# A change to a kernel

A Trainium2 kernel in raw Bass. Each change is traced through the code before it is run; then its result is given, and at the end why.

## The inputs

From the reference program:

~~~python
kernel_name = 'mk_early_fusion_d1_tok_img768_r4_7f7ecd'
~~~

The reference program's inputs, by name, type and shape:

~~~text
x: float32 [16, 3, 224, 224]
txt: float32 [16, 512, 192]
L0_tok_W: float32 [192, 768]
L0_tok_b: float32 [192]
L0_attn_W_in: float32 [192, 902]
L0_attn_conv_w: float32 [512, 4]
L0_attn_conv_b: float32 [512]
L0_attn_dt_bias: float32 [6]
L0_attn_A_log: float32 [6]
L0_attn_D: float32 [6]
L0_attn_norm_w: float32 [384]
L0_attn_W_out: float32 [384, 192]
L0_ffn_Ws: float32 [192, 9]
L0_ffn_bs: float32 [9]
L0_ffn_W1: float32 [9, 192, 768]
L0_ffn_b1: float32 [9, 768]
L0_ffn_W2: float32 [9, 768, 192]
L0_ffn_b2: float32 [9, 192]
~~~

## The kernel

This version passes the check below. Parts that the changes do not touch are left out, as marked.

~~~python
import numpy as np
from contextlib import ExitStack
import concourse.bass as bass
from concourse import mybir
TIMES = 16
N_PATCH = 196
N_TEXT = 512
POSITIONS = N_PATCH + N_TEXT
D = 192
DK0 = 128
DK1 = D - DK0
P = 128
POS_TILE = P // TIMES
GT = 3
GROUPS = -(-POSITIONS // (POS_TILE * GT))
TILES = GROUPS * GT
TOKENS = POSITIONS * TIMES
ROWS = TILES * P
D_INNER = 384
HEADS = 6
HEADDIM = 64
D_STATE = 64
PIX = 768
EXPERTS = 9
D_FF = 768
FCH = D_FF // P
SLOT_TILES = TOKENS // P + EXPERTS
# ... lines 28 to 30 left out
X_SCALE = 2.0 ** 10
PK = 2 * D
E_ROWS = DK1 + 2
class Group:
    def __init__(self, j, r, cycle=2):
        self.j, self.r, self.cycle = j, r, cycle
        self.par = r % 2
    @property
    def n(self):
        return self.j * self.cycle + self.r
    def shift(self, d):
        q = self.r + d
        return Group(self.j + q // self.cycle, q % self.cycle, self.cycle)
# ... lines 44 to 49 left out
class Chain:
    def __init__(self, eng, sem, n, per):
        self.eng, self.sem, self.n, self.per, self.k = eng, sem, n, per, 0
    def step(self, ins):
        self.k += 1
        ins.then_inc(self.sem, 1)
    def sync(self):
        at_least(self.eng, self.sem, self.n * self.per + self.k)
    def link(self, ins):
        self.step(ins)
        self.sync()
    def done(self):
        assert self.k == self.per, (self.k, self.per)
def build_kernel(nc, x, txt, tok_W, tok_b, W_in, conv_w, conv_b, dt_bias, A_log, D_skip, norm_w, W_out,
                 Ws, bs, W1, b1, W2, b2, out):
    f32, bf16, f16, i32 = mybir.dt.float32, mybir.dt.bfloat16, mybir.dt.float16, mybir.dt.int32
    ALU, ACT, AX = mybir.AluOpType, mybir.ActivationFunctionType, mybir.AxisListType
    h_rows = nc.dram_tensor("h_rows", (ROWS, D), f32).ap()
# ... lines 68 to 71 left out
    with ctx:
# ... lines 73 to 83 left out
        ones = sb("ones", [P, P])
# ... lines 85 to 92 left out
        magnitude, magnitude_all, bits, scale, inverse = [sb(n, [P, 4]) for n in
                                                          ("magnitude", "magnitude_all", "bits", "scale", "inverse")]
        inv_h, inv_out, g_scale, neg_inv_out, inv_logit, inv_in, inv_in2 = [
            sb(n, [P, 1]) for n in ("inv_h", "inv_out", "g_scale", "neg_inv_out", "inv_logit", "inv_in", "inv_in2")]
        sizes, sizes2 = sb("sizes", [P, EXPERTS + 1]), sb("sizes2", [P, EXPERTS + 1])
        g_scale_row = sb("g_scale_row", [2, P], f16)
# ... lines 99 to 116 left out
        b1_in, b1_hi, b1_lo = sb("b1_in", [P, B1C]), sb("b1_hi", [P, B1C], f16), sb("b1_lo", [P, B1C], f16)
        B2P = EXPERTS * D // B2R
        b2_in, b2_hi, b2_lo = sb("b2_in", [B2P, B2R]), sb("b2_hi", [B2P, B2R], f16), sb("b2_lo", [B2P, B2R], f16)
        HALF = 8 * 224
        RB = 2 * 3 * 14
        ET = N_PATCH // 2
# ... lines 123 to 137 left out
        arena = sb("arena", [P, ARENA])
        stage = arena[:, 0:STAGE]
        XTW = RB * 14
        XT = [[arena[:, STAGE + (2 * r + u) * XTW:STAGE + (2 * r + u + 1) * XTW] for u in range(2)] for r in range(2)]
        patch_WT = arena[:, STAGE + 4 * XTW:STAGE + 4 * XTW + 6 * D].rearrange("p (c i d) -> p c i d", c=3, i=2)
        class Area:
            def __init__(self, at=0):
                self.at = at
            def take(self, size, parts=P):
                a = arena[0:parts, self.at:self.at + size]
                self.at += size
                assert self.at <= ARENA, self.at
# ... lines 150 to 165 stand in the diff
        n32 = k3(ar.take(GT * D), D)
        nAC = ar.take(GT * P).bitcast(f16).rearrange("p (a k t) -> p a k t", a=2, k=GT)
        nD = ar.take(GT * P // 2).bitcast(f16).rearrange("p (k t) -> p k t", k=GT)
        nE = ar.take(GT * P // 2).bitcast(f16).rearrange("p (k t) -> p k t", k=GT)
        decay_in = ar.take(GT * HEADS * TIMES)
        decay = ar.take(GT * HEADS * TIMES)
        G_m = k3(ar.take(GT * P), P)
        M_all = ar.take(GT * HEADS * P).rearrange("p (k h t) -> p k h t", k=GT, h=HEADS)
# ... lines 174 to 203 left out
        seg0, count, before, total_e, tiles_e, tile_end, slot0 = [rt.take(EXPERTS) for _ in range(7)]
# ... lines 205 to 208 left out
        SL = SLOT_TILES
        sums, = [rt.take(2 * SL)]
        row_f, empty, time_f, past = rt.take(SL), rt.take(SL), rt.take(SL), rt.take(SL * EXPERTS).rearrange("p (i e) -> p i e", e=EXPERTS)
# ... lines 212 to 230 left out
        ps = ctx.enter_context(nc.psum_tensor("ps", [P, 8, 512], f32))
# ... lines 232 to 236 left out
        ld_b = sem("ld_b")
        mx_v = sem("mx_v")
        mx_done = sem("mx_done")
        sc_v = sem("sc_v")
        sc_g = sem("sc_g")
        cv_hi = sem("cv_hi")
        cv_lo = sem("cv_lo")
        bias_v = sem("bias_v")
        ld_pix = sems("ld_pix", 2)
        txt_copied = sem("txt_copied")
        pad_zeroed = sem("pad_zeroed")
# ... lines 248 to 255 left out
        pix_ev_a = sem("pix_ev_a")
        pix_ev_v = sem("pix_ev_v")
        emb_mm = sem("emb_mm")
        emb_v = sem("emb_v")
        st_emb = sems("st_emb", 2)
# ... lines 261 to 324 left out
        two_mm = sem("two_mm")
        mix_c = sem("mix_c")
        mix_done = sem("mix_done")
        block = ctx.enter_context(nc.Block())
# ... lines 329 to 335 stand in the diff
        MX_FIRST, MX_V = 8, 13
        SC_ROUTER, SC_ALL = 18, 29
        DT_LINKS = 9 + LOG1P_TERMS - 1
        RT_COUNT, RT_SLOT = 16, 35
        SM_LINKS = 8
        WP_BANKS = ((0, 5), (5, 5), (10, 4))
        T2_BANK = (2, 3, 4)
        Y_BANK = (7, 6, 7)
        O_BANK, O_COL = (1, 1, 0), (0, D, 0)
        def pix_move(group, u, q, w0, nw_):
            src = ps[:, 1 + 3 * u + q, 0:nw_ * RB].rearrange("p (w r) -> p w r", r=RB)
            dst = XT[group.par][u].rearrange("p (r w) -> p w r", w=14)[:, w0:w0 + nw_]
            return dst, src
        def valid(group, total=GROUPS):
            n = group.n
            return not isinstance(n, int) or 0 <= n < total
        LOOP0, LOOP1 = 6, 28
        SLOT_LOOP0, SLOT_LOOP1 = 4, 92
        def pipeline(eng, step, first=-1, loop0=LOOP0, loop1=LOOP1, last=GROUPS + 3, cycle=2):
            for n in range(first, loop0):
                step(Group(n // cycle, n % cycle, cycle))
            with eng.Fori(loop0 // cycle, loop1 // cycle) as j:
                for r in range(cycle):
# ... lines 359 to 365 stand in the diff
                between()
# ... lines 367 to 375 stand in the diff
            pipeline(eng, step, -2, SLOT_LOOP0, SLOT_LOOP1, SLOT_TILES + 1, 4)
        def slot_valid(group):
            return valid(group, SLOT_TILES)
        def form_M(eng, k):
            g = G_m[:, k, :].rearrange("p (n j) -> p n j", j=TIMES).unsqueeze(1).to_broadcast([P, HEADS, POS_TILE, TIMES])
            d = decay.rearrange("p (k h j) -> p k h j", k=GT, h=HEADS)[:, k].unsqueeze(2).to_broadcast([P, HEADS, POS_TILE, TIMES])
            return eng.tensor_tensor(M_all[:, k].rearrange("p h (n j) -> p h n j", j=TIMES), g, d, ALU.mult)
        @block.sync
        def _(sp):
            sp.dma_start(patch_W, tok_W.rearrange("(a p) k -> p a k", a=2)).then_inc(ld_pw, 16)
            sp.dma_start(pix[0], x_blocks[0:RB, 0:HALF]).then_inc(ld_pix[0], 16)
            sp.dma_start(pix[1], x_blocks[0:RB, HALF:2 * HALF]).then_inc(ld_pix[1], 16)
            def load_pix(group):
                for u in range(2):
# ... lines 390 to 393 left out
                    sp.dma_start(pix[u], x_blocks[bass.ds(row0, RB), u * HALF:(u + 1) * HALF]).then_inc(ld_pix[u], 16)
            def load_stage(e):
                one = lambda ap: ap[bass.ds(e, 1)].rearrange("a p f -> p (a f)") if len(ap.shape) == 3 else ap[bass.ds(e, 1)]
                sp.dma_start(stage[:, 0:D_FF], one(W1[:, 0:DK0, :])).then_inc(ld_stage, 16)
                for i in range(2):
                    sp.dma_start(stage[i * DK1:(i + 1) * DK1, D_FF:2 * D_FF], one(W1[:, DK0:D, :])).then_inc(ld_stage, 16)
# ... lines 400 to 403 left out
            def patch_step(s):
# ... lines 405 to 407 left out
                if valid(prv, 8):
                    for b in range(2):
                        entry = prv.n * 2 + b
                        if not isinstance(entry, int):
                            entry = sp.snap(entry)
                        at_least(sp, emb_v, 2 * prv.n + b + 1)
                        sp.dma_start(emb_rows[:, bass.ds(entry, 1)], hp[b].unsqueeze(1)).then_inc(st_emb[b], 16)
                e = s.shift(1).n
                if not isinstance(e, int):
# ... lines 417 to 427 stand in the diff
                    row0 = sp.snap(row0)
                return dst, row0, s
            def load_h(group):
                dst, row0, s = load_rows(h_in[group.par], group, ld_h)
                at_least(sp, x32_done, group.n - 1)
                sp.dma_start(dst, h_rows[bass.ds(row0, GT * P), :].rearrange("(k p) d -> p k d", p=P)).then_inc(ld_h[group.par], 16)
            def load_res(group):
                dst, row0, s = load_rows(rows[group.par][:, :, D:2 * D], group, ld_res)
                at_least(sp, st_rows[group.par], 16 * group.j)
                sp.dma_start(dst, h_rows[bass.ds(row0, GT * P), :].rearrange("(k p) d -> p k d", p=P)).then_inc(ld_res[group.par], 16)
            def store_rows(group):
# ... lines 439 to 442 left out
                sp.dma_start(ffn_rows[bass.ds(row0, GT * P), :].rearrange("(k p) d -> p k d", p=P), rows[group.par]).then_inc(st_rows[group.par], 16)
            def step(group):
                if valid(group.shift(2)):
                    load_h(group.shift(2))
                if valid(group.shift(-3)):
                    store_rows(group.shift(-3))
                if valid(group.shift(-1)):
                    load_res(group.shift(-1))
                e = split_of(group)
                if e is not None:
                    if e + 1 < EXPERTS:
                        sp.wait_ge(cv_hi, e + 1)
                        sp.wait_ge(cv_lo, e + 1)
                        load_stage(e + 1)
                if e == 1:
                    sp.wait_ge(bias_v, 4)
                    for r, (one, two) in enumerate(((b1_hi, b2_hi), (b1_lo, b2_lo))):
                        sp.dma_start(b1_rows[r].rearrange("(p c) -> p c", c=B1C), one[:, :]).then_inc(st_b, 16)
                        sp.dma_start(b2_rows[r].rearrange("(p c) -> p c", c=B2R), two[:, :]).then_inc(st_b, 16)
# ... lines 462 to 468 stand in the diff
        @block.gpsimd
        def _(pool):
            pool.memset(zeros, 0.0).then_inc(prep_g, 1)
            pool.memset(ident[:, :], 0.0).then_inc(prep_g, 1)
# ... lines 473 to 480 left out
            pool.dma_start(h_rows[TOKENS:ROWS, :].rearrange("(p a) d -> p (a d)", p=96),
                           zeros[0:96, :]).then_inc(pad_zeroed, 16)
            blocks = [[-TIMES, POS_TILE], [0, TIMES]]
            up_blocks = [[TIMES, POS_TILE], [0, TIMES]]
            pool.affine_select(out=later[:, :], in_=later[:, :], compare_op=ALU.is_gt, fill=0.0, base=0,
# ... lines 486 to 488 left out
            pool.wait_ge(prep_g, 9)
            pool.affine_select(out=later[:, :], in_=later[:, :], compare_op=ALU.is_ge, fill=0.0, base=TIMES - 1,
                               pattern=up_blocks, channel_multiplier=-1).then_inc(prep_g, 1)
            pool.affine_select(out=causal[:, :], in_=causal[:, :], compare_op=ALU.is_ge, fill=0.0, base=0,
# ... lines 493 to 506 stand in the diff
                settle(pool, settled_g)
                neg, shift, mean = {id(rs1): (neg1, shift1, mv1), id(rs2): (neg2, shift2, mv2), id(rsy): (None, None, None)}[id(dst)]
                tmp = {id(rs1): var1, id(rs2): var2, id(rsy): ms}[id(dst)]
                ch.link(pool.tensor_scalar(tmp, src, scale / times ** 2, EPS / times ** 2, ALU.mult, ALU.add))
# ... lines 511 to 520 left out
            def step(group):
                nxt, prv, pp = group.shift(1), group.shift(-1), group.shift(-2)
                if valid(prv):
                    at_least(pool, dec_done, prv.n + 1)
                    at_least(pool, Gm_done, prv.n + 1)
                    at_least(pool, y_mm, 3 * prv.n)
                    form_M(pool, 1).then_inc(M_g, 1)
                if valid(nxt):
                    at_least(pool, x32_done, nxt.n)
                if valid(nxt):
                    power(mv1.rearrange("p (k s) -> p s k", s=2)[:, 1, :], rs1, ln1_p, nxt, 1.0, ln1_c, 6 * (nxt.n + 1), X_SCALE)
                if valid(prv):
                    form_M(pool, 2).then_inc(M_g, 1)
                if valid(nxt):
                    at_least(pool, xhi_done, nxt.n + 1)
                    lo_parts(xn_h, xn32).then_inc(xlo_done, 1)
                if valid(pp):
                    at_least(pool, n32_done, pp.n)
                if valid(pp):
                    power(mv2.rearrange("p (k s) -> p s k", s=2)[:, 1, :], rs2, ln2_p, pp, 1.0, ln2_c, 6 * (pp.n + 1), X_SCALE)
                if valid(pp):
                    at_least(pool, nhi_done, pp.n + 1)
                    lo_parts(rows_h[pp.par], n32).then_inc(nlo_done, 1)
                if valid(prv):
                    power(ssq, rsy, rsy_c, prv, 1.0 / D_INNER, sq_done, 3 * (prv.n + 1))
                if valid(group):
                    at_least(pool, silu_done, 4 * group.n + 3)
                    at_least(pool, y1_done, 3 * group.n)
                    for k in range(GT):
                        ins = pool.tensor_tensor(
                            xD[:, k, :].rearrange("p (h e) -> p h e", h=HEADS),
# ... lines 552 to 557 stand in the diff
            pool.iota(iota_q, [[1, P]], base=0, channel_multiplier=0, allow_small_or_imprecise_dtypes=True).then_inc(rt_g, 1)
            pool.iota(iota_i, [[1, SL]], base=0, channel_multiplier=0, allow_small_or_imprecise_dtypes=True).then_inc(rt_g, 1)
            pool.iota(iota_i16, [[1, SL]], base=0, channel_multiplier=0, allow_small_or_imprecise_dtypes=True).then_inc(rt_g, 1)
            pool.iota(row_p1, [[1, 1]], base=1, channel_multiplier=1, allow_small_or_imprecise_dtypes=True).then_inc(rt_g, 1)
            pool.memset(earlier_rows[:, :], 1.0).then_inc(rt_g, 1)
            pool.wait_ge(rt_g, 5)
            pool.affine_select(out=earlier_rows[:, :], in_=earlier_rows[:, :], compare_op=ALU.is_gt, fill=0.0, base=0,
# ... lines 565 to 575 left out
            def scatter(t):
# ... lines 577 to 582 left out
                pool.indirect_dma_start(out_rows, bass.IndirectOffsetOnAxis(ap=ids_out[:, t.r:t.r + 1], axis=0),
                                        mixed[t.par], None,
                                        bounds_check=TOKENS - 1, oob_is_err=False).then_inc(f_out[t.r], 16)
# ... lines 586 to 592 left out
        def _(act):
# ... lines 594 to 608 left out
                act.dma_start(ws_in[i * DK1:(i + 1) * DK1, EXPERTS:2 * EXPERTS], Ws[DK0:D, :]).then_inc(ld_w, 16)
            act.dma_start(bs_in[:, :], bs.rearrange("(a c) -> a c", a=1)).then_inc(ld_w, 16)
            act.dma_start(nw, norm_w.rearrange("(c p) -> p c", p=P), allow_slow_non_contiguous=True).then_inc(ld_w, 16)
            act.dma_start(b1_in[:, :], b1.rearrange("e f -> (e f)").rearrange("(p c) -> p c", c=B1C)).then_inc(ld_b, 16)
            act.dma_start(b2_in[:, :], b2.rearrange("e f -> (e f)").rearrange("(p c) -> p c", c=B2R)).then_inc(ld_b, 16)
# ... lines 614 to 619 stand in the diff
                    act.dma_start(WsE[DK1 + r:DK1 + r + 1, :], bs_h[:, r * EXPERTS:(r + 1) * EXPERTS]).then_inc(ld_w, 16)
            def patch_step(s):
                if valid(s, 8):
# ... lines 623 to 630 stand in the diff
                def tanh(q):
                    if not valid(group):
                        return
                    at_least(act, proj_mm, 4 * group.n + q + 1)
# ... lines 635 to 639 left out
                    if q < 3:
                        act.activation(zs[par][:, q, :], ps[:, b, 0:384], ACT.Tanh, scale=inv_in[:, 0:1])
                        act.activation(xs[par][:, q, :], ps[:, b + 1, 0:384], ACT.Tanh, scale=inv_in[:, 0:1]).then_inc(th_done, 1)
                    else:
                        act.activation(Bs[par], ps[0:D_STATE, b, 0:384], ACT.Tanh, scale=inv_in[0:D_STATE, 0:1])
                        act.activation(Cs[par], ps[0:D_STATE, b + 1, 0:384], ACT.Tanh, scale=inv_in[0:D_STATE, 0:1]).then_inc(th_done, 1)
# ... lines 646 to 653 left out
                def move_y(k):
# ... lines 655 to 659 left out
                    act.activation(yT[:, k, :], ps[:, T2_BANK[k], 0:384], ACT.Copy).then_inc(t2_ev, 1)
                def move_split(AC, DD, E, sem_):
                    act.activation(AC, ps[:, 0, 0:384].bitcast(f16).rearrange("p (a k t) -> p a k t", a=2, k=GT), ACT.Copy).then_inc(sem_, 1)
                    src = ps[:, 1, 0:192].bitcast(f16).rearrange("p (k t) -> p k t", k=GT)
                    act.activation(DD, src, ACT.Copy).then_inc(sem_, 1)
                    act.activation(E[0:DK1], src[0:DK1], ACT.Copy).then_inc(sem_, 1)
# ... lines 666 to 670 left out
                if valid(prv):
# ... lines 672 to 674 left out
                    act.activation(decay, ps[:, 6, 0:GT * HEADS * TIMES], ACT.Exp).then_inc(E_done, 1)
                tanh(1)
                square(0)
                if valid(nxt):
# ... lines 679 to 681 left out
                    for k in range(GT):
                        last = act.activation(xn32[:, k, :], h_in[nxt.par][:, k, :], ACT.Identity, scale=rs1[:, k:k + 1], bias=shift1[:, k:k + 1])
                    last.then_inc(x32_done, 1)
                    at_least(act, x32_done, nxt.n + 1)
                    act.activation(xn_h[:, :, 0:D], xn32, ACT.Copy).then_inc(xhi_done, 1)
                if valid(p3):
                    at_least(act, lg_read, p3.n + 1)
                    act.activation(le_, ld_, ACT.Exp, scale=inv_logit[:, 0:1]).then_inc(sm_exp, 1)
# ... lines 690 to 700 left out
                if valid(pp):
                    at_least(act, ln2_p, 4 * (pp.n + 1))
                    at_least(act, nlo_done, pp.n)
                    for k in range(GT):
                        last = act.activation(n32[:, k, :], rows[pp.par][:, k, D:2 * D], ACT.Identity, scale=rs2[:, k:k + 1], bias=shift2[:, k:k + 1])
                    last.then_inc(n32_done, 1)
                    at_least(act, n32_done, pp.n + 1)
                    act.activation(rows_h[pp.par][:, :, 0:D], n32, ACT.Copy).then_inc(nhi_done, 1)
# ... lines 709 to 712 left out
                if e is not None:
                    act.wait_ge(ld_stage, 64 * (EXPERTS + e + 1))
                    act.wait_ge(sc_v, SC_ALL)
                    act.activation(W1A[:, e, :], stage[:, 0:D_FF], ACT.Identity, scale=scale[:, 2:3])
                    act.activation(W1D[:, e, :], stage[:, D_FF:2 * D_FF], ACT.Identity, scale=scale[:, 2:3])
                    act.activation(W2hi[:, e].rearrange("p c d -> p (c d)"), stage[:, 2 * D_FF:STAGE], ACT.Identity, scale=scale[:, 3:4]).then_inc(cv_hi, 1)
            pipeline(act, step)
            act.wait_ge(rt_g, 4)
            with act.Fori(0, TILES // HOT) as j:
# ... lines 722 to 724 left out
                act.activation(at_i[:, ks, 1, :], at_i[:, ks, 1, :], ACT.Identity, scale=row_p1).then_inc(hot_p, 1)
            act.wait_ge(rt_slots, 1)
            act.activation(sums, ps[:, 0, 0:2 * SL], ACT.Copy).then_inc(rt_a, 1)
            def slot_step(t):
                if slot_valid(t):
                    at_least(act, hid_mm, t.n + 1)
                    for i, bank in enumerate((3, 1)):
                        at_least(act, lo_done[i], t.n)
                        act.activation(g32[i].rearrange("p (b f) -> p b f", b=2), ps[:, bank:bank + 2, 0:384], ACT.Gelu, scale=inv_h[:, 0:1]).then_inc(gelu_done[i], 1)
                        at_least(act, gelu_done[i], t.n + 1)
                        at_least(act, two_mm, t.n - 1)
                        act.activation(g_hi[i][t.par], g32[i], ACT.Identity, scale=g_scale[:, 0:1]).then_inc(hi_done[i], 1)
            slot_pipeline(act, slot_step)
        @block.vector
        def _(dve):
            def cut(group):
                for u in range(2):
                    at_least(dve, ld_pix[u], 16 * (group.n + 1))
                    at_least(dve, pix_T, 2 * group.n + u - 1)
                    dve.tensor_copy(pix_by_patch[u].rearrange("p (w i j) -> p w i j", i=8, j=16),
                                    pix[u].rearrange("p (i w j) -> p w i j", i=8, j=16)).then_inc(pix_cut, 1)
                    if not isinstance(group.n, int) or group.n > 0:
                        move_pixels(group.shift(-1), u)
# ... lines 748 to 756 stand in the diff
            for n, bank in enumerate((0, 7, 4)):
                dve.tensor_copy(patch_WT[:, n], ps[:, bank, 0:2 * D].rearrange("p (i d) -> p i d", i=2)).then_inc(prep_v, 1)
            ch.k = 3
            def set_scales(cols, links):
                c = Chain(dve, sc_v, 0, 0)
                c.k = links
                c.link(dve.tensor_scalar(magnitude_all[:, cols], magnitude_all[:, cols], 2.0 ** -20, 2.0 ** 60, ALU.max, ALU.min))
                c.link(dve.tensor_scalar(bits[:, cols].bitcast(i32), magnitude_all[:, cols].bitcast(i32), 0x7f800000, None, ALU.bitwise_and))
                c.step(dve.tensor_scalar(scale[:, cols].bitcast(i32), bits[:, cols].bitcast(i32), -1.0, float(268 << 23), ALU.mult, ALU.add))
                c.link(dve.tensor_scalar(inverse[:, cols], bits[:, cols], 2.0 ** -14, None, ALU.mult))
                return c
            def between():
# ... lines 769 to 785 left out
                mx = Chain(dve, mx_v, 0, 0)
                def largest(dst, src):
                    return dve.tensor_reduce(dst, src, AX.X, ALU.max, apply_absolute_value=True)
                mx.step(largest(magnitude[:, 0:1], ws_in[:, :]))
                mx.step(largest(sizes[:, 0:1], Wa))
                mx.step(largest(sizes[:, 1:2], Wb))
                mx.step(dve.memset(sizes[:, 2:4], 0.0))
                mx.sync()
                mx.step(largest(sizes[0:1, 2:3], in_bias))
                mx.link(largest(sizes[0:1, 3:4], bs_in[:, :]))
# ... lines 796 to 801 stand in the diff
                sc.step(dve.tensor_scalar(inv_logit[:, :], inverse[:, 0:1], 1.0 / X_SCALE, None, ALU.mult))
                sc.link(dve.tensor_scalar(inv_in[:, :], inverse[:, 1:2], 1.0 / X_SCALE, None, ALU.mult))
                sc.link(dve.tensor_tensor(inv_in2[:, :], inv_in[:, :], inv_in[:, :], ALU.mult))
                sc.step(dve.tensor_scalar(causal_s[:, :], causal[:, :], inv_in2[:, :], None, ALU.mult))
                for src_a, src_b, bias, bias_hl, by, (A, B, DD, E) in (
# ... lines 807 to 813 left out
                    dve.scalar_tensor_tensor(bias_hl[1], bias, by[0:1], bias_hl[0], ALU.mult, ALU.subtract).then_inc(bias_v, 1)
                assert sc.k == SC_ROUTER, sc.k
            def patch_step(s):
# ... lines 817 to 822 left out
                if valid(prv, 8):
                    if not valid(prv.shift(-1)):
                        dve.wait_ge(ld_tb, 16)
                    for b in range(2):
                        at_least(dve, emb_mm, 2 * prv.n + b + 1)
                        at_least(dve, st_emb[b], 16 * prv.n)
                        dve.tensor_tensor(hp[b], ps[0:ET, 7 * b, 0:2 * D].rearrange("p (f d) -> p f d", f=2),
                                          tok_b_bc[0:ET, :].unsqueeze(1).to_broadcast([ET, 2, D]), ALU.add).then_inc(emb_v, 1)
# ... lines 831 to 863 stand in the diff
                e3 = lambda t: t.rearrange("p (k e) -> p k e", k=GT)
                bc = lambda t: t.unsqueeze(2).to_broadcast([P, GT, EXPERTS])
                cd = Chain(dve, dt_c, group.n, DT_LINKS)
                def silu(q):
# ... lines 868 to 871 left out
                    if q < 3:
# ... lines 873 to 877 left out
                        dve.scalar_tensor_tensor(xs[par][:, q, :], xs[par][:, q, :], 1.0, ps[:, b + 1, 0:384], ALU.add, ALU.mult).then_inc(silu_done, 1)
                    else:
                        dve.scalar_tensor_tensor(Bs[par], Bs[par], 1.0, ps[0:D_STATE, b, 0:384], ALU.add, ALU.mult)
                        dve.scalar_tensor_tensor(Cs[par], Cs[par], 1.0, ps[0:D_STATE, b + 1, 0:384], ALU.add, ALU.mult).then_inc(silu_done, 1)
                def y_tile(k):
# ... lines 883 to 889 left out
                    dve.tensor_tensor(y[:, k, :], ps[:, Y_BANK[k], 0:384], xD[:, k, :], ALU.add).then_inc(y1_done, 1)
                    at_least(dve, y1_done, 3 * prv.n + k + 1)
                    dve.scalar_tensor_tensor(y[:, k, :], y[:, k, :], inv_in2[:, 0:1], zs[prv.par][:, k, :], ALU.mult, ALU.mult).then_inc(y2_done, 1)
# ... lines 893 to 902 left out
                if valid(prv):
                    at_least(dve, E_done, prv.n + 1)
                    dve.tensor_tensor(decay.rearrange("p (s j) -> p s j", j=TIMES), decay.rearrange("p (s j) -> p s j", j=TIMES),
                                      dts.unsqueeze(2).to_broadcast([P, SH, TIMES]), ALU.mult).then_inc(dec_done, 1)
# ... lines 907 to 924 left out
                if valid(pp):
                    at_least(dve, rsy_c, 2 * (pp.n + 1))
                    at_least(dve, ld_res[pp.par], 16 * (pp.j + 1))
                    for k in range(GT):
                        at_least(dve, o_mm, 3 * pp.n + max(k + 1, 2))
                        dve.scalar_tensor_tensor(rows[pp.par][:, k, D:2 * D], ps[:, O_BANK[k], O_COL[k]:O_COL[k] + D], rsy[:, k:k + 1],
                                                 rows[pp.par][:, k, D:2 * D], ALU.mult, ALU.add).then_inc(h2_done, 1)
                if valid(p3):
                    cs.sync()
                    dve.tensor_tensor(e3(ld_), lg, bc(lmax), ALU.subtract).then_inc(lg_read, 1)
# ... lines 935 to 990 left out
                if sm_on:
                    cs.sync()
                    cs.done()
                    dve.scalar_tensor_tensor(rows[p3.par][:, :, 2 * D:ROW_W].rearrange("p k a -> p (k a)"), r_now, 0.5, pmax,
                                             ALU.is_gt, ALU.mult).then_inc(row_done, 1)
                if dt_on:
# ... lines 997 to 1007 left out
                    dve.tensor_tensor(decay_in.rearrange("p (s j) -> p s j", j=TIMES),
                                      a_.unsqueeze(2).to_broadcast([P, SH, TIMES]),
                                      causal16[:, :].unsqueeze(1).to_broadcast([P, SH, TIMES]), ALU.mult).then_inc(dec_in_done, 1)
                if valid(group):
                    at_least(dve, G_mm, group.n + 1)
                    at_least(dve, M_v, group.n)
# ... lines 1014 to 1019 stand in the diff
                    s1, s2 = scale[:, 2:3], scale[:, 3:4]
                    dve.scalar_tensor_tensor(W1B[:, e, :], stage[:, 0:D_FF], s1, W1A[:, e, :], ALU.mult, ALU.subtract)
                    dve.scalar_tensor_tensor(W1E[0:DK1, e, :], stage[0:DK1, D_FF:2 * D_FF], s1[0:DK1], W1D[0:DK1, e, :], ALU.mult, ALU.subtract)
                    dve.scalar_tensor_tensor(W2lo[:, e].rearrange("p c d -> p (c d)"), stage[:, 2 * D_FF:STAGE], s2,
                                             W2hi[:, e].rearrange("p c d -> p (c d)"), ALU.mult, ALU.subtract).then_inc(cv_lo, 1)
# ... lines 1025 to 1065 left out
            with dve.Fori(0, TILES // HOT) as j:
                k0 = dve.snap(j * HOT)
                ks = bass.ds(k0, HOT)
                dve.tensor_tensor(at_i[:, ks, 1, :], iota_i16.unsqueeze(1).to_broadcast([P, HOT, SL]),
                                  slot_i[:, ks].unsqueeze(2).to_broadcast([P, HOT, SL]), ALU.is_equal).then_inc(hot_i, 1)
# ... lines 1071 to 1073 left out
                dve.tensor_tensor(at_i[:, ks, 0, :], at_i[:, ks, 1, :], iota_i16[:, ks].unsqueeze(2).to_broadcast([P, HOT, SL]), ALU.mult).then_inc(hot_k, 1)
# ... lines 1075 to 1080 left out
            rc.link(dve.tensor_scalar(empty, sums[:, SL:2 * SL], 0.5, float(ROWS), ALU.is_lt, ALU.mult))
            rc.link(dve.scalar_tensor_tensor(row_f, sums[:, 0:SL], float(P), sums[:, SL:2 * SL], ALU.mult, ALU.add))
            rc.link(dve.scalar_tensor_tensor(row_f, row_f, -1.0, empty, ALU.add, ALU.add))
            rc.link(dve.tensor_copy(row_ids, row_f))
            rc.link(dve.tensor_scalar(row_tmp, row_ids, TIMES - 1, None, ALU.bitwise_and))
# ... lines 1086 to 1091 stand in the diff
            for b in range(2):
                last = dve.memset(fE[b][DK1:E_ROWS, :], X_SCALE)
            last.then_inc(rt_done, 1)
            def slot_step(t):
                nxt, prv = t.shift(1), t.shift(-1)
# ... lines 1097 to 1102 left out
                if slot_valid(prv):
# ... lines 1104 to 1115 left out
                    dve.scalar_tensor_tensor(mixed[prv.par], o[:, D:2 * D], wo, mixed[prv.par], ALU.mult, ALU.add).then_inc(mix_done, 1)
                if slot_valid(t):
                    for i in range(2):
                        at_least(dve, hi_done[i], t.n + 1)
                        at_least(dve, two_mm, t.n - 1)
                        dve.scalar_tensor_tensor(g_lo[i][t.par], g32[i], g_scale[:, 0:1], g_hi[i][t.par], ALU.mult, ALU.subtract).then_inc(lo_done[i], 1)
            slot_pipeline(dve, slot_step)
        @block.tensor
        def _(pe):
# ... lines 1125 to 1127 left out
            for c, bank in enumerate((0, 7, 4)):
                for i in range(2):
                    for a in range(2):
                        last = nc.tensor.transpose(ps[:, bank, i * D + a * 96:i * D + (a + 1) * 96], pw[:, a, i, :, c], ident[0:96, 0:96])
            last.then_inc(prep_pe, 1)
            def patch_step(s):
                prv = s.shift(-1)
                if valid(s, 8):
                    for u in range(2):
# ... lines 1137 to 1141 left out
                        for q, (w0, nw_) in enumerate(WP_BANKS):
                            for w in range(nw_):
                                last = nc.tensor.transpose(ps[:, 1 + 3 * u + q, w * RB:(w + 1) * RB], pix_by_patch[u][:, (w0 + w) * P:(w0 + w + 1) * P], ident[0:RB, 0:RB])
                        last.then_inc(pix_T, 1)
                if valid(prv, 8):
                    at_least(pe, pix_ev_a, 2 * (prv.n + 1))
                    at_least(pe, pix_ev_v, 2 * (prv.n + 1))
                    for b in range(2):
                        at_least(pe, emb_v, 2 * (prv.n - 1) + b + 1)
                        for f in range(2):
                            for m in range(6):
                                c, u = m // 2, m % 2
                                col = (b * 3 + c) * N_PATCH + f * ET
                                last = nc.tensor.matmul(ps[0:ET, 7 * b, f * D:(f + 1) * D], XT[prv.par][u][:, col:col + ET], patch_WT[:, c, u, :],
                                                        start=(m == 0), stop=(m == 5))
                        last.then_inc(emb_mm, 1)
# ... lines 1158 to 1161 left out
            def step(group):
                nxt, prv, pp, p3 = group.shift(1), group.shift(-1), group.shift(-2), group.shift(-3)
                par = group.par
                def split_T(src, sem_):
                    AC, DD = ps[:, 0, :].bitcast(f16), ps[:, 1, :].bitcast(f16)
                    for k in range(GT):
                        nc.tensor.transpose(AC[:, k * P:(k + 1) * P], src[:, k, 0:DK0], ident_h[:, :])
                        nc.tensor.transpose(AC[:, (GT + k) * P:(GT + k + 1) * P], src[:, k, D + DK1:PK], ident_h[:, :])
                        last = nc.tensor.transpose(DD[:, k * P:(k + 1) * P], src[:, k, DK0:D + DK1], ident_h[:, :])
                    last.then_inc(sem_, 1)
                def proj(group, q):
# ... lines 1173 to 1181 left out
                    for m, (T, W, n) in enumerate(((xAC[:, 0], WiA, P), (xAC[:, 0], WiB, P), (xAC[:, 1], WiA, P), (xDD, WiD, P), (xE, WiE, E_ROWS))):
                        if q < 3:
                            for i, (c0, c1) in enumerate(((0, 384), (384, PROJ))):
                                last = nc.tensor.matmul(ps[:, b + i, 0:c1 - c0], T[0:n, q], W[0:n, c0:c1], start=m == 0, stop=m == 4)
                        else:
                            for i in range(2):
                                c0 = PROJ + i * D_STATE
                                last = nc.tensor.matmul(ps[0:D_STATE, b + i, 0:384], W[0:n, c0:c0 + D_STATE], T[0:n].rearrange("p k t -> p (k t)"),
                                                        start=m == 0, stop=m == 4)
                    last.then_inc(proj_mm, 1)
                def y_tile(k):
# ... lines 1193 to 1204 left out
                    for h in range(HEADS):
                        last = nc.tensor.matmul(ps[:, Y_BANK[k], h * HEADDIM:(h + 1) * HEADDIM], M_all[:, k, h, :],
# ... lines 1207 to 1216 left out
                if valid(p3):
                    at_least(pe, t3_ev, 3 * (p3.n + 1))
                    for k in range(GT):
                        o = ps[:, 0, 384 + k * EXPERTS:384 + (k + 1) * EXPERTS]
                        for m, (T, W) in enumerate(((nAC[:, 0, k], WsA[:, :]), (nAC[:, 0, k], WsB[:, :]), (nAC[:, 1, k], WsA[:, :]),
                                                    (nD[:, k], WsD[:, :]), (nE[0:E_ROWS, k], WsE[0:E_ROWS, :]))):
                            last = nc.tensor.matmul(o, T, W, start=m == 0, stop=m == 4)
                    last.then_inc(lg_mm, 1)
                if valid(pp):
                    for k in range(GT):
                        at_least(pe, t2_ev, 3 * pp.n + k + 1)
                        for c in range(3):
                            last = nc.tensor.matmul(ps[:, O_BANK[k], O_COL[k]:O_COL[k] + D], yT[:, k, c * P:(c + 1) * P], Wo[:, c, :],
# ... lines 1230 to 1246 left out
                if valid(prv):
                    at_least(pe, t2_ev, 3 * prv.n)
                    for k in range(GT):
# ... lines 1250 to 1253 left out
                        for c in range(3):
                            last = nc.tensor.transpose(ps[:, T2_BANK[k], c * P:(c + 1) * P], y[:, k, c * P:(c + 1) * P], ident[:, :])
# ... lines 1256 to 1258 left out
                if valid(group):
                    at_least(pe, silu_done, 4 * (group.n + 1))
                    for k in range(GT):
                        last = nc.tensor.matmul(ps[:, 7, k * P:(k + 1) * P], Bs[par][:, k * P:(k + 1) * P], Cs[par][:, k * P:(k + 1) * P],
# ... lines 1263 to 1297 left out
            def slot_step(t):
                nxt, prv = t.shift(1), t.shift(-1)
                if slot_valid(t):
                    e = load_expert(t)
                    at_least(pe, fx_ev, t.n + 1)
                    T = fT[t.par]
                    at_least(pe, gelu_done[0], t.n)
                    at_least(pe, gelu_done[1], t.n)
                    for c in range(FCH):
                        for m, (W, n, r) in enumerate(((W1A, P, T[:, 0:P]), (W1A, P, T[:, P:2 * P]), (W1B, P, T[:, 0:P]),
                                                       (W1D, P, T[:, 2 * P:3 * P]), (W1E, E_ROWS, fE[t.par][0:E_ROWS, :]))):
                            for i, bank in ((1, 1), (0, 3)):
                                o = ps[:, bank + c // 3, (c % 3) * P:(c % 3 + 1) * P]
                                lhs = W[0:n, 0, c * P:(c + 1) * P] if i else W[0:n, bass.ds(e, 1), c * P:(c + 1) * P]
                                last = nc.tensor.matmul(o, lhs, r, start=m == 0, stop=m == 4)
# ... lines 1313 to 1315 left out
                if slot_valid(nxt):
# ... lines 1317 to 1319 left out
                    for i, col in enumerate((0, D + DK1, DK0)):
                        last = nc.tensor.transpose(fx[:, i * P:(i + 1) * P], tok_h[nxt.r][:, col:col + P], ident_h[:, :])
                    last.then_inc(fx_mm, 1)
                if slot_valid(prv):
                    at_least(pe, mix_done, prv.n - 1)
                    for i in (1, 0):
# ... lines 1326 to 1328 left out
                        for c in range(FCH):
                            hi, lo = g_hi[i][prv.par][:, c * P:(c + 1) * P], g_lo[i][prv.par][:, c * P:(c + 1) * P]
# ... lines 1331 to 1334 left out
                        last = nc.tensor.matmul(o, g_scale_row[:, :], b2h[:, 0, :] if i else b2h[:, bass.ds(ep, 1), :], start=False, stop=True)
# ... lines 1336 to 1358 left out
~~~

## The check

Each version is built for the chip and then run in the instruction-level simulator with its race detector on. The run must end, and the outputs must be finite and agree with the reference within bounds. A version can fail by a data race, a semaphore race, a deadlock, NaN or inf, wrong values, a read of memory that it has not written, or a refusal by the build. The simulator fills memory that was never written with NaN and refuses most reads of bytes that still belong to an earlier tile. The race detector takes semaphore waits and drains, with what follows from them, as order. Queue order serves between TensorE's matmuls and transposes, except in the row-tile case below; on another engine it does not order a compute instruction's write after an earlier compute instruction's read, whatever the distance. It also counts as data races, when nothing orders them, two engines on one PSUM bank and 32-partition quadrant, reads included; two matmuls from different row tiles of one tiling mode into one bank and quadrant; and two Pool instructions in which different Q7 cores both read or both write the same 16 partitions, the cores being counted from each operand's start partition. A wait on an engine's compute instruction covers its earlier compute instructions. Most reads of SBUF or PSUM bytes last written under another tensor's name are refused, padding included.

## Change 1, to the kernel above

~~~diff
--- before.py
+++ after.py
@@ -150,16 +150,16 @@
                 return a
         ar = Area(STAGE)
         k3 = lambda ap, w: ap.rearrange("p (k w) -> p k w", w=w)
+        zs = [k3(ar.take(GT * D_INNER), D_INNER) for _ in range(2)]
+        xs = [k3(ar.take(GT * D_INNER), D_INNER) for _ in range(2)]
+        Bs = [ar.take(GT * P, D_STATE) for _ in range(2)]
+        Cs = [ar.take(GT * P, D_STATE) for _ in range(2)]
         h_in = [k3(ar.take(GT * D), D) for _ in range(2)]
         xn32 = k3(ar.take(GT * D), D)
         xn_h = k3(ar.take(GT * D).bitcast(f16), PK)
         xAC = ar.take(GT * P).bitcast(f16).rearrange("p (a k t) -> p a k t", a=2, k=GT)
         xDD = ar.take(GT * P // 2).bitcast(f16).rearrange("p (k t) -> p k t", k=GT)
         xE = ar.take(GT * P // 2).bitcast(f16).rearrange("p (k t) -> p k t", k=GT)
-        zs = [k3(ar.take(GT * D_INNER), D_INNER) for _ in range(2)]
-        xs = [k3(ar.take(GT * D_INNER), D_INNER) for _ in range(2)]
-        Bs = [ar.take(GT * P, D_STATE) for _ in range(2)]
-        Cs = [ar.take(GT * P, D_STATE) for _ in range(2)]
         rows_flat = [ar.take(GT * ROW_W) for _ in range(2)]
         rows = [k3(r, ROW_W) for r in rows_flat]
         rows_h = [k3(r.bitcast(f16), 2 * ROW_W) for r in rows_flat]
@@ -329,7 +329,7 @@
         def pair(q):
             return 2 + 2 * (q % 2)
         x_blocks = x.rearrange("b c (h i) w -> (b c h) (i w)", i=16)
-        emb_rows = h_rows[0:N_PATCH * TIMES, :].rearrange("(f p b) d -> p b f d", f=2, b=TIMES)
+        emb_rows = h_rows[N_TEXT * TIMES:TOKENS, :].rearrange("(f p b) d -> p b f d", f=2, b=TIMES)
         out_rows = out.rearrange("b n d -> (b n) d")
         N_SMALL_LOADS = 21
         PREP_V = 17
@@ -359,7 +359,7 @@
                     step(Group(j, r, cycle))
             for n in range(loop1, last):
                 step(Group(n // cycle, n % cycle, cycle))
-        def patch_pipeline(eng, step, between=None):
+        def patch_pipeline(eng, step, between=None, later_on=None):
             step(Group(0, 0))
             step(Group(0, 1))
             if between:
@@ -367,9 +367,12 @@
             with eng.Fori(1, 3) as j:
                 step(Group(j, 0))
                 step(Group(j, 1))
-            for n in range(6, 9):
-                step(Group(n // 2, n % 2))
-        SPLIT_AT = [-1, 0, 1, 2, 3, 4, 5, LOOP1, LOOP1 + 1]
+            step(Group(3, 0))
+            if later_on:
+                later_on()
+            step(Group(3, 1))
+            step(Group(4, 0))
+        SPLIT_AT = [0, 1, 2, 3, 4, 5, LOOP1, LOOP1 + 1, LOOP1 + 2]
         def split_of(group):
             return SPLIT_AT.index(group.n) if isinstance(group.n, int) and group.n in SPLIT_AT else None
         def slot_pipeline(eng, step):
@@ -417,11 +420,6 @@
                     e = sp.snap(e)
                 at_least(sp, mx_done, s.n + 1)
                 load_stage(e if not isinstance(e, int) or e < EXPERTS else 0)
-            patch_pipeline(sp, patch_step)
-            sp.wait_ge(pad_zeroed, 16)
-            sp.wait_ge(st_emb[0], 16 * 8)
-            sp.wait_ge(st_emb[1], 16 * 8)
-            sp.wait_ge(txt_copied, 16)
             def load_rows(dst, group, s):
                 row0 = group.n * (GT * P)
                 if not isinstance(row0, int):
@@ -462,7 +460,13 @@
                     sp.wait_ge(st_b, 64)
                     sp.dma_start(W1E[DK1:E_ROWS, :, :].rearrange("a e f -> a (e f)"), b1_rows).then_inc(ld_experts, 16)
                     sp.dma_start(b2h[:, :, :].rearrange("a e f -> a (e f)"), b2_rows).then_inc(ld_experts, 16)
-            load_h(Group(0, 0))
+            def first_rows():
+                sp.wait_ge(txt_copied, 16)
+                load_h(Group(0, 0))
+            patch_pipeline(sp, patch_step, None, first_rows)
+            sp.wait_ge(pad_zeroed, 16)
+            sp.wait_ge(st_emb[0], 16 * 8)
+            sp.wait_ge(st_emb[1], 16 * 8)
             pipeline(sp, step)
             for r in range(4):
                 sp.wait_ge(f_out[r], 16 * ((SLOT_TILES - r + 3) // 4))
@@ -493,14 +497,12 @@
                                pattern=blocks, channel_multiplier=1).then_inc(prep_g, 1)
             pool.iota(iota9p9[:, :], [[1, EXPERTS]], base=9, channel_multiplier=0,
                       allow_small_or_imprecise_dtypes=True).then_inc(prep_g, 1)
-            pool.wait_ge(ld_pix[1], 16)
-            pool.dma_start(h_rows[N_PATCH * TIMES:TOKENS, :].rearrange("(n b) d -> n b d", b=TIMES),
+            pool.wait_ge(ld_pix[1], 16 * 3)
+            pool.dma_start(h_rows[0:N_TEXT * TIMES, :].rearrange("(n b) d -> n b d", b=TIMES),
                            txt.rearrange("b n d -> n b d")).then_inc(txt_copied, 16)
             RMAX = bass.bass_isa.ReduceOp.max
             pool.wait_ge(mx_v, MX_FIRST)
             pool.partition_all_reduce(magnitude_all[:, 0:2], magnitude[:, 0:2], P, RMAX).then_inc(sc_g, 1)
-            pool.wait_ge(mx_v, MX_V)
-            pool.partition_all_reduce(magnitude_all[:, 2:4], magnitude[:, 2:4], P, RMAX).then_inc(sc_g, 1)
             def power(src, dst, sem_, group, scale, ready, count, times=1.0):
                 ch = Chain(pool, sem_, group.n, 2 if dst is rsy else 4)
                 at_least(pool, ready, count)
@@ -552,6 +554,9 @@
                             xs[group.par][:, k, :].rearrange("p (h e) -> p h e", h=HEADS),
                             D_bc[:, :].unsqueeze(2).to_broadcast([P, HEADS, HEADDIM]), ALU.mult)
                     ins.then_inc(xD_done, 1)
+                if isinstance(group.n, int) and group.n == -1:
+                    pool.wait_ge(mx_v, MX_V)
+                    pool.partition_all_reduce(magnitude_all[:, 2:4], magnitude[:, 2:4], P, RMAX).then_inc(sc_g, 1)
             pipeline(pool, step)
             pool.wait_ge(st_rows[0], 16 * (GROUPS // 2))
             pool.wait_ge(st_rows[1], 16 * (GROUPS // 2))
@@ -614,6 +619,7 @@
             def between():
                 act.wait_ge(ld_w, 16 * N_SMALL_LOADS)
                 act.activation(neg_A[:, :], small_in[:, 0:6], ACT.Exp).then_inc(prep_a, 1)
+            def later_on():
                 act.wait_ge(bias_v, 2)
                 for r in range(2):
                     act.dma_start(WiE[DK1 + r:DK1 + r + 1, :], in_bias_h[:, r, :]).then_inc(ld_w, 16)
@@ -623,8 +629,10 @@
                     for u in range(2):
                         act.wait_ge(pix_T, s.n * 2 + u + 1)
                         at_least(act, emb_mm, 2 * (s.n - 1))
-                        act.activation(*pix_move(s, u, 0, *WP_BANKS[0]), ACT.Copy).then_inc(pix_ev_a, 1)
-            patch_pipeline(act, patch_step, between)
+                        for q in (0, 1):
+                            last = act.activation(*pix_move(s, u, q, *WP_BANKS[q]), ACT.Copy)
+                        last.then_inc(pix_ev_a, 1)
+            patch_pipeline(act, patch_step, between, later_on)
             def step(group):
                 nxt, prv, pp, p3 = group.shift(1), group.shift(-1), group.shift(-2), group.shift(-3)
                 par = group.par
@@ -748,9 +756,7 @@
             def move_pixels(group, u):
                 at_least(dve, pix_T, group.n * 2 + u + 1)
                 at_least(dve, emb_mm, 2 * (group.n - 1))
-                for q in (1, 2):
-                    last = dve.tensor_copy(*pix_move(group, u, q, *WP_BANKS[q]))
-                last.then_inc(pix_ev_v, 1)
+                dve.tensor_copy(*pix_move(group, u, 2, *WP_BANKS[2])).then_inc(pix_ev_v, 1)
             ch = Chain(dve, prep_v, 0, 0)
             cut(Group(0, 0))
             dve.wait_ge(prep_pe, 1)
@@ -796,6 +802,8 @@
                 mx.step(dve.tensor_reduce(magnitude[:, 1:2], sizes[:, 0:3], AX.X, ALU.max))
                 mx.step(dve.tensor_tensor(magnitude[:, 0:1], magnitude[:, 0:1], sizes[:, 3:4], ALU.max))
                 assert mx.k == MX_FIRST, mx.k
+                mx.sync()
+            def split_small():
                 dve.wait_ge(sc_g, 1)
                 sc = set_scales(slice(0, 2), 0)
                 s0, s1 = scale[:, 0:1], scale[:, 1:2]
@@ -831,33 +839,34 @@
                 at_least(dve, ld_stage, 64 * (s.n + 1))
                 dve.tensor_reduce(sizes[:, bass.ds(s.n, 1)], stage[:, 0:2 * D_FF], AX.X, ALU.max, apply_absolute_value=True)
                 dve.tensor_reduce(sizes2[:, bass.ds(s.n, 1)], stage[:, 2 * D_FF:STAGE], AX.X, ALU.max, apply_absolute_value=True).then_inc(mx_done, 1)
-            patch_pipeline(dve, patch_step, between)
-            dve.wait_ge(ld_b, 32)
-            dve.wait_ge(mx_done, EXPERTS)
-            mx = Chain(dve, mx_v, 0, 0)
-            mx.k = MX_FIRST
-            dve.wait_ge(sc_v, SC_ROUTER)
-            mx.step(dve.memset(sizes2[:, EXPERTS:EXPERTS + 1], 0.0))
-            mx.link(dve.tensor_reduce(sizes[:, EXPERTS:EXPERTS + 1], b1_in[:, :], AX.X, ALU.max, apply_absolute_value=True))
-            mx.link(dve.tensor_reduce(sizes2[0:B2P, EXPERTS:EXPERTS + 1], b2_in[:, :], AX.X, ALU.max, apply_absolute_value=True))
-            mx.step(dve.tensor_reduce(magnitude[:, 2:3], sizes[:, :], AX.X, ALU.max))
-            mx.step(dve.tensor_reduce(magnitude[:, 3:4], sizes2[:, :], AX.X, ALU.max))
-            assert mx.k == MX_V, mx.k
-            dve.wait_ge(sc_g, 2)
-            sc = set_scales(slice(2, 4), SC_ROUTER)
-            sc.step(dve.tensor_scalar(inv_h[:, :], inverse[:, 2:3], 1.0 / X_SCALE, None, ALU.mult))
-            sc.link(dve.tensor_scalar(g_scale[:, :], scale[:, 2:3], 2.0 ** -7, 2.0 ** 15, ALU.mult, ALU.min))
-            sc.link(dve.tensor_scalar(g_scale[:, :], g_scale[:, :], 2.0 ** -14, None, ALU.max))
-            sc.step(dve.tensor_scalar(g_scale_row[:, :], ones[0:2, :], g_scale[0:2, :], None, ALU.mult))
-            sc.link(dve.reciprocal(inv_out[:, :], g_scale[:, :]))
-            sc.link(dve.tensor_scalar(inv_out[:, :], inv_out[:, :], inverse[:, 3:4], None, ALU.mult))
-            sc.step(dve.tensor_scalar(neg_inv_out[:, :], inv_out[:, :], -1.0, None, ALU.mult))
-            assert sc.k == SC_ALL, sc.k
-            for src, hi, lo, by, n in ((b1_in, b1_hi, b1_lo, scale[:, 2:3], P), (b2_in, b2_hi, b2_lo, scale[:, 3:4], B2P)):
-                sc.link(dve.tensor_scalar(hi[:, :], src[:, :], by[0:n], None, ALU.mult))
-                dve.scalar_tensor_tensor(lo[:, :], src[:, :], by[0:n], hi[:, :], ALU.mult, ALU.subtract).then_inc(bias_v, 1)
+            patch_pipeline(dve, patch_step, between, split_small)
             dve.memset(xE[DK1:E_ROWS], X_SCALE)
             dve.memset(nE[DK1:E_ROWS], X_SCALE).then_inc(prep_v, 1)
+            def expert_scales():
+                dve.wait_ge(ld_b, 32)
+                dve.wait_ge(mx_done, EXPERTS)
+                mx = Chain(dve, mx_v, 0, 0)
+                mx.k = MX_FIRST
+                dve.wait_ge(sc_v, SC_ROUTER)
+                mx.step(dve.memset(sizes2[:, EXPERTS:EXPERTS + 1], 0.0))
+                mx.link(dve.tensor_reduce(sizes[:, EXPERTS:EXPERTS + 1], b1_in[:, :], AX.X, ALU.max, apply_absolute_value=True))
+                mx.link(dve.tensor_reduce(sizes2[0:B2P, EXPERTS:EXPERTS + 1], b2_in[:, :], AX.X, ALU.max, apply_absolute_value=True))
+                mx.step(dve.tensor_reduce(magnitude[:, 2:3], sizes[:, :], AX.X, ALU.max))
+                mx.step(dve.tensor_reduce(magnitude[:, 3:4], sizes2[:, :], AX.X, ALU.max))
+                assert mx.k == MX_V, mx.k
+                dve.wait_ge(sc_g, 2)
+                sc = set_scales(slice(2, 4), SC_ROUTER)
+                sc.step(dve.tensor_scalar(inv_h[:, :], inverse[:, 2:3], 1.0 / X_SCALE, None, ALU.mult))
+                sc.link(dve.tensor_scalar(g_scale[:, :], scale[:, 2:3], 2.0 ** -7, 2.0 ** 15, ALU.mult, ALU.min))
+                sc.link(dve.tensor_scalar(g_scale[:, :], g_scale[:, :], 2.0 ** -14, None, ALU.max))
+                sc.step(dve.tensor_scalar(g_scale_row[:, :], ones[0:2, :], g_scale[0:2, :], None, ALU.mult))
+                sc.link(dve.reciprocal(inv_out[:, :], g_scale[:, :]))
+                sc.link(dve.tensor_scalar(inv_out[:, :], inv_out[:, :], inverse[:, 3:4], None, ALU.mult))
+                sc.step(dve.tensor_scalar(neg_inv_out[:, :], inv_out[:, :], -1.0, None, ALU.mult))
+                assert sc.k == SC_ALL, sc.k
+                for src, hi, lo, by, n in ((b1_in, b1_hi, b1_lo, scale[:, 2:3], P), (b2_in, b2_hi, b2_lo, scale[:, 3:4], B2P)):
+                    sc.link(dve.tensor_scalar(hi[:, :], src[:, :], by[0:n], None, ALU.mult))
+                    dve.scalar_tensor_tensor(lo[:, :], src[:, :], by[0:n], hi[:, :], ALU.mult, ALU.subtract).then_inc(bias_v, 1)
             def step(group):
                 nxt, prv, pp, p3 = group.shift(1), group.shift(-1), group.shift(-2), group.shift(-3)
                 par = group.par
@@ -1014,6 +1023,8 @@
                     at_least(dve, M_g, 2 * group.n)
                     dve.tensor_tensor(G_m, ps[:, 7, 0:384].rearrange("p (k t) -> p k t", k=GT),
                                       causal_s[:, :].unsqueeze(1).to_broadcast([P, GT, P]), ALU.mult).then_inc(Gm_done, 1)
+                if isinstance(group.n, int) and group.n == -1:
+                    expert_scales()
                 e = split_of(group)
                 if e is not None:
                     dve.wait_ge(cv_hi, e + 1)
@@ -1086,6 +1097,10 @@
             rc.link(dve.tensor_copy(time_f, row_tmp))
             rc.link(dve.tensor_scalar(row_tmp, row_ids, 4, None, ALU.logical_shift_right))
             rc.link(dve.tensor_copy(row_f, row_tmp))
+            rc.step(dve.tensor_scalar(empty, row_f, N_TEXT - 0.5, -float(POSITIONS), ALU.is_gt, ALU.mult))
+            rc.link(dve.tensor_scalar(sums[:, 0:SL], row_f, POSITIONS - 0.5, float(POSITIONS), ALU.is_gt, ALU.mult))
+            rc.link(dve.scalar_tensor_tensor(empty, empty, float(N_PATCH), sums[:, 0:SL], ALU.add, ALU.add))
+            rc.link(dve.tensor_tensor(row_f, row_f, empty, ALU.add))
             rc.link(dve.scalar_tensor_tensor(row_f, time_f, float(POSITIONS), row_f, ALU.mult, ALU.add))
             dve.tensor_copy(out_ids, row_f).then_inc(rt_done, 1)
             dve.wait_ge(rt_done, 1)
~~~

### Trace

1. The diff, hunk by hunk.
 - `zs`, `xs`, `Bs`, `Cs` move to the front of `Area(STAGE)`, and `h_in` to `xE` move behind them.
 - `emb_rows` moves to DRAM rows `N_TEXT * TIMES:TOKENS`.
 - `patch_pipeline` gains `later_on`, called after `Group(3, 0)`. `SPLIT_AT` becomes 0..5, 28, 29, 30.
 - SP: `load_h(Group(0, 0))` goes into `first_rows`, behind `txt_copied` only. The `pad_zeroed` and `st_emb` waits follow the patch pipeline.
 - Pool: the text copy waits for `ld_pix[1]` at 48 and writes rows 0..8191. The second all-reduce moves to the end of step -1.
 - ACT: `later_on` holds the `bias_v` wait and the bias DMAs. ACT takes pixel pieces q=0,1 and DVE keeps q=2.
 - DVE: `between` is cut in two with `mx.sync()` added. `expert_scales` runs in step -1. Four instructions remap the output position.

2. Arena offsets from STAGE, in fp32 words. `XTW` = 84*14 = 1176, so the four `XT` take 0..4704 and `patch_WT` 4704..5856. New layout: `zs` 0..2304, `xs` 2304..4608, `Bs` 4608..5376, `Cs` 5376..6144, `h_in` 6144..7296, `xn32` to 7872, `xn_h` to 8448, `xAC` to 8832, `xDD` to 9024, `xE` to 9216. The old list also ended at 9216 (3072 + 2304 + 2304 + 768 + 768), so later views keep their offsets and the space total is unchanged.

3. Does the early `load_h(Group(0, 0))` overwrite `XT` or `patch_WT` while PE still reads them? It writes 6144..6720, above 5856. That overlap is absent. Whether `Wa`, `Wb`, `in_bias`, `zeros` or `pix` are arena views lying in 6144..6720 is decided in lines left out. `split_small` and the removed `pad_zeroed` wait would matter there, and the printed lines show no overlap.

4. Do the moved `zs`, `xs`, `Bs`, `Cs` clash with `XT`? Their first writes are the ACT `Tanh` instructions after `at_least(act, proj_mm, ...)`. The PE projections follow the patch matmuls `nc.tensor.matmul(ps[0:ET, 7 * b, ...], XT[...]...)`, and the Trainium skill (TensorE) states that matmuls start and complete in program order. The `proj_mm` wait therefore covers the last read of `XT` and `patch_WT`, whose own writers PE had waited for.

5. DRAM rows. `POSITIONS` = 708, `GROUPS` = 30, `ROWS` = 11520, `TOKENS` = 11328. Text is 512*16 = 8192 rows; the patches are 3136 = 2*98*16 rows at 8192..11327, which fits `(f p b)`. Group 0 reads rows 0..383, all text, and `first_rows` waits for `txt_copied` at 16. Group 1 is loaded in SP step -1. Padding and patch rows are read only after `pad_zeroed` and both `st_emb` at 128.

6. Does the sequence model need the old position order? A 128-row tile holds 8 positions with 16 times each, and `blocks` and `up_blocks` step by `TIMES`, so the causal relation stays inside one position. Positions may be permuted if the output index follows.

7. Output index, with p = row >> 4:
 - p = 0: `empty` = 0, `sums` = 0, then 0 + 196 + 0, so output position 196.
 - p = 511: 707.
 - p = 512: -708 + 196 + 0 = -512, so position 0. p = 707: 195.
 - An empty slot has row -1 + 11520 = 11519, so p = 719, time 15. The shift is -708 + 196 + 708 = 196, and the id is 10620 + 915 = 11535. This exceeds `TOKENS - 1` = 11327 and is dropped, as the old 11339 was.
 - Other padding rows would already have collided under the old formula (row 11328 gave id 708), so their exclusion has to come from the routing, which keeps the same row numbers.

8. Hazards of those four instructions. `empty` and `sums` were last read by `rc.link` instructions, so their reads are complete. The first new one is an `rc.step` writing `empty`; the second writes `sums` and is linked, and its `sync` waits for the full count, covering both. The third and fourth are linked. No assertion stands between the new lines and `dve.tensor_copy(out_ids, row_f)`. `RT_SLOT` = 35 is used in lines left out, and the chain continues past the one-hot loop. The ACT write of `sums` comes before, through `rt_a`. The operands are fp32 SBUF views with scalar constants, legal on DVE.

9. Can the patch phase deadlock? Pool waits for the third `pix[1]` load, which needs SP and DVE cuts. DVE no longer waits for `sc_g` in `between`, so early DVE steps do not need Pool's first reduce. `mx_v` reaches 8 in `between`. Pool then issues the first reduce. DVE finishes step 6 and meets `sc_g` >= 1. ACT finishes step 6 and waits for `bias_v` >= 2. DVE step 6 needs embedding 5, which needs ACT pixels up to group 5, already done. SP after step 6 waits only for Pool's text copy. No cycle appears. Waiting for 48 on `ld_pix[1]` is unambiguous: load n+1 of that buffer follows the cut of load n, and the cut waits for `16 * (group.n + 1)`.

10. Removing the `sc_g` wait from `between` removes an order: the later `sizes[:, bass.ds(s.n, 1)]` writes could pass the reads of `sizes[:, 0:3]` and `sizes[:, 3:4]`. The added `mx.sync()` waits for all 8 steps, so that order is restored.

11. Pixel moves. For each u, ACT reads banks 1+3u and 2+3u and DVE reads 3+3u: {1,2} against {3}, {4,5} against {6}. No bank is shared between the two. `last.then_inc(pix_ev_a, 1)` sits on the second move and covers the first. PE waits for both counts at `2 * (prv.n + 1)` before the matmul. The wait before PE overwrites the transpose banks is in lines left out.

12. Step -1. Pool's `power` needs DVE's `ln1_c`, and `lo_parts` needs ACT's `xhi_done`; neither needs expert scales, because `split_of` is None at -1. Pool then waits for `mx_v` 13. In `expert_scales` DVE raises it from 8 to 13 after `ld_b`, `mx_done` 9 and `sc_v` 18. Pool gives `sc_g` 2 and DVE reaches `sc_v` 29. ACT wants 29 first in step 0. `bias_v` goes 2 to 4, and SP asks for 4 only at e = 1.

13. Stage buffer. The patch phase ends with the reload of expert 0, ten loads, and ACT e=0 waits for 64*10. At step 0 SP waits for `cv_hi` and `cv_lo` 1 and loads expert 1. A middle one: e=5 at step 5. The last, e=8 at step 30, waits for 64*18, and its load is issued at step 29. Step 30 lies below the end, 33. SP's loads of h and residual rows precede the split waits in each step, so ACT and DVE get their inputs.

14. Does the later e=8 split meet Pool's post-pipeline writes to the arena? Pool waits for `st_rows` at 240 on both. The store of group 29 is in SP step 32 and needs DVE's step 32 `row_done`, after DVE's step 30 reads. DVE had waited for `cv_hi` 9, so ACT's reads are covered as well.

15. Weighing. Nothing printed fails. The riskiest new access is the early DMA into `h_in[0]`: it is closed against `XT` and `patch_WT` by 6144 >= 5856 and against DRAM by `sp.wait_ge(txt_copied, 16)`. What remains is an unseen arena placement of setup weights or `zeros`, which would be a data race. The forecast is a pass.

Verdict before the run: it passes the check (chance of passing: 77 in 100).

### Result

The version passed the check.

## Why change 1 passed

A near version failed with a data race:

~~~text
RaceCondition: Single-core race (core 0)
WRITE(arena) without proper synchronization with prior op READ(arena) which is PE instruction #399, but this WRITE is only synchronized with PE instructions through #352. The current op is SDMA packets on HWDGE queue of SP (qSPDynamicHW) engines 0,1,2,3,4,5,6,7,8,9,10,11,12,13,14,15 (#61 on engine 0).
Prior Instruction I-5015 :  PE Matmult out=[dt.float32@ps_set+3776:[[4096, 98], [1, 192]]] in=[dt.float32@arena_set+7392:[[23948, 128], [1, 192]], dt.float32@arena_set+3374:[[23948, 128], [1, 98]]] start_tensor_calc=True stop_tensor_calc=False tile_size=(128, 128) tile_position=(0, 0) 
[cut]
~~~

From that version to this one:

~~~diff
--- before.py
+++ after.py
@@ -153,4 +153,6 @@
         zs = [k3(ar.take(GT * D_INNER), D_INNER) for _ in range(2)]
         xs = [k3(ar.take(GT * D_INNER), D_INNER) for _ in range(2)]
+        Bs = [ar.take(GT * P, D_STATE) for _ in range(2)]
+        Cs = [ar.take(GT * P, D_STATE) for _ in range(2)]
         h_in = [k3(ar.take(GT * D), D) for _ in range(2)]
         xn32 = k3(ar.take(GT * D), D)
@@ -159,6 +161,4 @@
         xDD = ar.take(GT * P // 2).bitcast(f16).rearrange("p (k t) -> p k t", k=GT)
         xE = ar.take(GT * P // 2).bitcast(f16).rearrange("p (k t) -> p k t", k=GT)
-        Bs = [ar.take(GT * P, D_STATE) for _ in range(2)]
-        Cs = [ar.take(GT * P, D_STATE) for _ in range(2)]
         rows_flat = [ar.take(GT * ROW_W) for _ in range(2)]
         rows = [k3(r, ROW_W) for r in rows_flat]
~~~

The place most likely to break is the early `load_h(Group(0, 0))`. `first_rows` issues it after SP's `Group(3, 0)` step, where the last embedding wait is `emb_v` >= 12, for group 5. The matmuls of groups 6 and 7 may still be reading `XT` and `patch_WT`. Previously the load followed both `st_emb` waits at 128, which implied that every patch matmul was done.

Address separation now keeps it right: `Bs` and `Cs` are taken before `h_in`. `STAGE` is 2688 words, so `patch_WT` fills 7392..8544 and `h_in[0]` is 8832..9408.

In the near version `Bs` and `Cs` came after `xE`, so `h_in[0]` was 7296..7872, across `patch_WT`. The message shows this pair: the prior read is a matmul at `arena_set+7392` (`patch_WT`, c=0, u=0) and at 3374 (`XT[0][0]` column 686, which is b=1, f=1), and the unordered write is a DMA on `qSPDynamicHW`. `XT[0]` is used by even groups, so this is likely group 6; the message does not name the destination address of the write.

The deciding rule, that a DMA write over bytes that an engine other than the issuing one reads needs a wait covering that read, comes from the check and the message.

On a chip. No chip run of this version is shown, and a pass in the simulator leaves that open.

The trace in hindsight. The forecast was right. Steps 2 and 3 decided it: `h_in` starts at 6144 after STAGE, `patch_WT` ends at 5856, and the early load therefore misses it. Step 4 covers the buffers that still overlap, through `proj_mm` and matmul order. Parts of steps 4 (the wait for the writers of `patch_WT`), 9 (the order of the pixel loads), 13 (the count of ten loads) and 14 (SP's wait before the store) rest on left-out lines. The pass settles, for the simulator, step 3's doubt about `Wa`, `Wb`, `in_bias`, `zeros` and `pix`, and step 11's unseen wait before the transposes.

To carry over. When a DMA load is moved ahead of a phase's final waits, compute the arena offsets of its destination against every buffer that the unfinished matmuls still read, and check which engine count the issuing queue has really waited for.
